# 64x64-tiled QK and V projections, V spread over both halves of pq, and an earlier scores_s2 in the TensorE loop

A Trainium2 kernel in raw Bass, reviewed for correctness before it was run.

## The reference

~~~python
import numpy as np
import jax
import jax.numpy as jnp
def _softmax(x, axis=-1):
    return jax.nn.softmax(x, axis=axis)
def _gelu(x):
    return jax.nn.gelu(x, approximate=True)
def _silu(x):
    return jax.nn.silu(x)
def _sigmoid(x):
    return jax.nn.sigmoid(x)
def _layernorm(x, axis=-1, eps=1e-05):
    m = jnp.mean(x, axis=axis, keepdims=True)
    v = jnp.var(x, axis=axis, keepdims=True)
    return (x - m) / jnp.sqrt(v + eps)
def _scatter_add(tgt, idx, src, axis=0):
    return tgt.at[idx].add(src)
def _segment_sum(src, seg, n):
    return jax.ops.segment_sum(src, seg, n)
kernel_name = 'mk_conv_seq_d1_conv_nhwc128_r4_9134ee'
def setup_inputs(seed: int=0):
    np.random.seed(seed)
    _w = jnp.asarray
    def _rec_inputs():
        import jax
        import jax.numpy as jnp
        _gk = jax.random.key(seed)
        x = -0.000125 + 0.9999 * jax.random.normal(jax.random.fold_in(_gk, 1), (8, 16, 128, 32), jnp.float32)
        return x
    x = _rec_inputs()
    def _L0_conv_setup():
        import jax, jax.numpy as jnp
        import numpy as np
        DIM, HEADS = (32, 4)
        WH, WW = (4, 32)
        SH, SW = (2, 2)
        H, W, B = (16, 128, 8)
        N = WH * WW
        HD = DIM // HEADS
        SCALE = HD ** (-0.5)
        NHW, NWW = (H // WH, W // WW)
        NWIN = NHW * NWW
        def _rel_pos_index():
            coords = np.stack(np.meshgrid(np.arange(WH), np.arange(WW), indexing='ij'))
            flat = coords.reshape(2, -1)
            rel = (flat[:, :, None] - flat[:, None, :]).transpose(1, 2, 0)
            rel[:, :, 0] += WH - 1
            rel[:, :, 1] += WW - 1
            rel[:, :, 0] *= 2 * WW - 1
            return rel.sum(-1)
        def _attn_mask():
            img = np.zeros((H, W))
            cnt = 0
            for h in (slice(0, -WH), slice(-WH, -SH), slice(-SH, None)):
                for w in (slice(0, -WW), slice(-WW, -SW), slice(-SW, None)):
                    img[h, w] = cnt
                    cnt += 1
            mw = img.reshape(NHW, WH, NWW, WW).transpose(0, 2, 1, 3).reshape(-1, N)
            diff = mw[:, None, :] - mw[:, :, None]
            return np.where(diff != 0, -100.0, 0.0).astype(np.float32)
        _RPI = _rel_pos_index()
        _MASK = _attn_mask()
        def _layernorm(x, g, b):
            m = jnp.mean(x, axis=-1, keepdims=True)
            v = jnp.mean(jnp.square(x - m), axis=-1, keepdims=True)
            return (x - m) * jax.lax.rsqrt(v + 1e-05) * g + b
        key = jax.random.key(seed)
        ks = jax.random.split(key, 6)
        s = 0.02
        return {'x': jax.random.normal(ks[0], (B, H, W, DIM), jnp.float32), 'g1': jnp.ones((DIM,), jnp.float32), 'b1': jnp.zeros((DIM,), jnp.float32), 'qkv_w': jax.random.normal(ks[1], (DIM, 3 * DIM), jnp.float32) * s, 'qkv_b': jnp.zeros((3 * DIM,), jnp.float32), 'rpb': jax.random.normal(ks[2], ((2 * WH - 1) * (2 * WW - 1), HEADS), jnp.float32) * s, 'proj_w': jax.random.normal(ks[3], (DIM, DIM), jnp.float32) * s, 'proj_b': jnp.zeros((DIM,), jnp.float32), 'g2': jnp.ones((DIM,), jnp.float32), 'b2': jnp.zeros((DIM,), jnp.float32), 'fc1_w': jax.random.normal(ks[4], (DIM, 4 * DIM), jnp.float32) * s, 'fc1_b': jnp.zeros((4 * DIM,), jnp.float32), 'fc2_w': jax.random.normal(ks[5], (4 * DIM, DIM), jnp.float32) * s, 'fc2_b': jnp.zeros((DIM,), jnp.float32)}
    _L0_conv_all = _L0_conv_setup()
    _L0_conv_in = {k: v for k, v in _L0_conv_all.items() if k in ('g1', 'b1', 'qkv_w', 'qkv_b', 'rpb', 'proj_w', 'proj_b', 'g2', 'b2', 'fc1_w', 'fc1_b', 'fc2_w', 'fc2_b')}
    del _L0_conv_all
    return {'x': x, 'L0_conv_g1': _L0_conv_in['g1'], 'L0_conv_b1': _L0_conv_in['b1'], 'L0_conv_qkv_w': _L0_conv_in['qkv_w'], 'L0_conv_qkv_b': _L0_conv_in['qkv_b'], 'L0_conv_rpb': _L0_conv_in['rpb'], 'L0_conv_proj_w': _L0_conv_in['proj_w'], 'L0_conv_proj_b': _L0_conv_in['proj_b'], 'L0_conv_g2': _L0_conv_in['g2'], 'L0_conv_b2': _L0_conv_in['b2'], 'L0_conv_fc1_w': _L0_conv_in['fc1_w'], 'L0_conv_fc1_b': _L0_conv_in['fc1_b'], 'L0_conv_fc2_w': _L0_conv_in['fc2_w'], 'L0_conv_fc2_b': _L0_conv_in['fc2_b']}
def reference(x, L0_conv_g1, L0_conv_b1, L0_conv_qkv_w, L0_conv_qkv_b, L0_conv_rpb, L0_conv_proj_w, L0_conv_proj_b, L0_conv_g2, L0_conv_b2, L0_conv_fc1_w, L0_conv_fc1_b, L0_conv_fc2_w, L0_conv_fc2_b):
    import jax
    import jax.numpy as jnp
    def _L0_conv_ref(x, g1, b1, qkv_w, qkv_b, rpb, proj_w, proj_b, g2, b2, fc1_w, fc1_b, fc2_w, fc2_b):
        import jax, jax.numpy as jnp
        import numpy as np
        DIM, HEADS = (32, 4)
        WH, WW = (4, 32)
        SH, SW = (2, 2)
        H, W, B = (16, 128, 8)
        N = WH * WW
        HD = DIM // HEADS
        SCALE = HD ** (-0.5)
        NHW, NWW = (H // WH, W // WW)
        NWIN = NHW * NWW
        def _rel_pos_index():
            coords = np.stack(np.meshgrid(np.arange(WH), np.arange(WW), indexing='ij'))
            flat = coords.reshape(2, -1)
            rel = (flat[:, :, None] - flat[:, None, :]).transpose(1, 2, 0)
            rel[:, :, 0] += WH - 1
            rel[:, :, 1] += WW - 1
            rel[:, :, 0] *= 2 * WW - 1
            return rel.sum(-1)
        def _attn_mask():
            img = np.zeros((H, W))
            cnt = 0
            for h in (slice(0, -WH), slice(-WH, -SH), slice(-SH, None)):
                for w in (slice(0, -WW), slice(-WW, -SW), slice(-SW, None)):
                    img[h, w] = cnt
                    cnt += 1
            mw = img.reshape(NHW, WH, NWW, WW).transpose(0, 2, 1, 3).reshape(-1, N)
            diff = mw[:, None, :] - mw[:, :, None]
            return np.where(diff != 0, -100.0, 0.0).astype(np.float32)
        _RPI = _rel_pos_index()
        _MASK = _attn_mask()
        def _layernorm(x, g, b):
            m = jnp.mean(x, axis=-1, keepdims=True)
            v = jnp.mean(jnp.square(x - m), axis=-1, keepdims=True)
            return (x - m) * jax.lax.rsqrt(v + 1e-05) * g + b
        mask = jnp.asarray(_MASK)
        y = _layernorm(x, g1, b1)
        y = jnp.roll(y, (-SH, -SW), axis=(1, 2))
        xw = y.reshape(B, NHW, WH, NWW, WW, DIM).transpose(0, 1, 3, 2, 4, 5)
        xw = xw.reshape(B * NWIN, N, DIM)
        qkv = (xw @ qkv_w + qkv_b).reshape(B * NWIN, N, 3, HEADS, HD)
        qkv = qkv.transpose(2, 0, 3, 1, 4)
        q, k, v = (qkv[0] * SCALE, qkv[1], qkv[2])
        attn = jnp.einsum('bhid,bhjd->bhij', q, k)
        bias = rpb[_RPI.reshape(-1)].reshape(N, N, HEADS).transpose(2, 0, 1)
        attn = attn + bias[None]
        attn = attn.reshape(B, NWIN, HEADS, N, N) + mask[None, :, None]
        attn = jax.nn.softmax(attn.reshape(B * NWIN, HEADS, N, N), axis=-1)
        o = jnp.einsum('bhij,bhjd->bhid', attn, v)
        o = o.transpose(0, 2, 1, 3).reshape(B * NWIN, N, DIM)
        o = o @ proj_w + proj_b
        o = o.reshape(B, NHW, NWW, WH, WW, DIM).transpose(0, 1, 3, 2, 4, 5)
        o = o.reshape(B, H, W, DIM)
        o = jnp.roll(o, (SH, SW), axis=(1, 2))
        x = x + o
        z = _layernorm(x, g2, b2)
        z = jax.nn.gelu(z @ fc1_w + fc1_b, approximate=False) @ fc2_w + fc2_b
        return x + z
    def _gn(v, G=32, eps=1e-05):
        B_, H_, W_, C_ = v.shape
        g = v.reshape(B_, H_, W_, G, C_ // G)
        m = jnp.mean(g, axis=(1, 2, 4), keepdims=True)
        s = jnp.var(g, axis=(1, 2, 4), keepdims=True)
        return ((g - m) / jnp.sqrt(s + eps)).reshape(v.shape)
    def _ln_c(v, eps=1e-06):
        m = jnp.mean(v, axis=-1, keepdims=True)
        s = jnp.var(v, axis=-1, keepdims=True)
        return (v - m) / jnp.sqrt(s + eps)
    def _ln_t(v, eps=1e-05):
        m = jnp.mean(v, axis=-1, keepdims=True)
        s = jnp.var(v, axis=-1, keepdims=True)
        return (v - m) / jnp.sqrt(s + eps)
    def _to_tokens(v):
        B_, H_, W_, C_ = v.shape
        return v.reshape(B_, H_ * W_, C_)
    def _from_tokens(t, like):
        return t.reshape(like.shape)
    x = _L0_conv_ref(x, L0_conv_g1, L0_conv_b1, L0_conv_qkv_w, L0_conv_qkv_b, L0_conv_rpb, L0_conv_proj_w, L0_conv_proj_b, L0_conv_g2, L0_conv_b2, L0_conv_fc1_w, L0_conv_fc1_b, L0_conv_fc2_w, L0_conv_fc2_b)
    return x
_drawn_inputs = setup_inputs
def setup_inputs(seed=0):
    import zlib
    import numpy as np
    out = dict(_drawn_inputs(seed))
    spreads = {'L0_conv_g1': (1.0, 0.6),
     'L0_conv_b1': (0.0, 0.8),
     'L0_conv_qkv_b': (0.0, 0.738),
     'L0_conv_proj_b': (0.0, 0.1),
     'L0_conv_g2': (1.0, 0.6),
     'L0_conv_b2': (0.0, 0.8),
     'L0_conv_fc1_b': (0.0, 0.592),
     'L0_conv_fc2_b': (0.0, 0.1)}
    factors = {'L0_conv_qkv_w': 8.0,
     'L0_conv_rpb': 8.0,
     'L0_conv_proj_w': 6.383,
     'L0_conv_fc1_w': 4.332,
     'L0_conv_fc2_w': 3.306}
    for name, (base, spread) in spreads.items():
        noise = np.random.default_rng([zlib.crc32(name.encode()), seed]).standard_normal(out[name].shape)
        drawn = base * np.exp(spread * noise) if base else spread * noise
        out[name] = jnp.asarray(drawn.astype(out[name].dtype))
    for name, factor in factors.items():
        out[name] = (out[name] * factor).astype(out[name].dtype)
    return out
~~~

## The kernel before

This version passed the check below.

Parts that the change does not touch are left out, as marked.

~~~python
from contextlib import ExitStack
import concourse.bass as bass
from concourse import mybir
B, H, W, C = 8, 16, 128, 32
HEADS, HD = 4, 8
WH, WW, SHIFT = 4, 32, 2
TOK = WH * WW
GW = W // WW
NG = H // WH
WPI = GW * NG
F = 4 * C
IMG = WPI * C
SCALE = HD ** -0.5
EPS = 1e-5
SLOT_PARTS = ((0, 0, 0, 1, 2, 1), (2, 1, 0, 0, 0, 1))
HIGH, MID, LOW = 0, 1, 2
AUX = 6
NBUF = 3
ROW = GW * 2 * NG * TOK
PAIRS = B * WPI // 2
PPI = WPI // 2
GROUPS = PAIRS // 2
OCTETS = PAIRS // 4
LEAD = 4
AV_LAG = 2
NPROB = 4
_WIDTHS = dict(g1=1, b1=1, qkb=1, qks=1, colscale=128, wqk=128, ident=128, id3=32,
# ... lines 28 to 32 left out
NPCOL = _at
PSPLIT = PCOL["g2"][0]
def swin_kernel(nc, x, params, rel_i_in, rel_j_in, aux_in, scratch, rel_scratch, out):
    fp32, bf16 = mybir.dt.float32, mybir.dt.bfloat16
    ALU, ACT, AX = mybir.AluOpType, mybir.ActivationFunctionType, mybir.AxisListType
    with ExitStack() as ctx:
        def sb(name, shape, dt=fp32):
            return ctx.enter_context(nc.sbuf_tensor(name, shape, dt))
        def sem(name):
            return ctx.enter_context(nc.semaphore(name))
        def two(name):
            return [sem(name + "0"), sem(name + "1")]
        X = sb("X", [128, B * IMG])
# ... lines 46 to 94 left out
        def psum(name, cols):
            return ctx.enter_context(nc.psum_tensor(name, [128, cols], fp32))
# ... lines 97 to 153 left out
        def gather_first(eng, part, qk):
            eng.wait_ge(d_scr[part], 16)
            eng.wait_ge((zero_q, zero_k)[qk][0], 1)
            for s in range(6):
                if SLOT_PARTS[qk][s] == part:
                    dst = (q_rows, k_rows)[qk][s:128:8, 0, :].rearrange("p (a n) -> p a n", n=512)
                    src = scratch[0, part].rearrange("u a k e n -> k e (u a) n")[qk]
                    eng.dma_start(dst[:, 4:8], src[:, 4:8]).then_inc(d_first, 16)
        def window_rows(P_, hh, wi):
            at = ((P_ % PPI // 2 * 2 + hh) * NG + 2 * (P_ % 2) + wi) * TOK
            return slice(at, at + TOK)
        def gathered(n):
            return 16 * (13 * (n // NBUF) + (12 if n % NBUF else 0))
        def gather(eng, n, part, qk):
            eng.wait_ge(d_scr[part], 16 * (n + 1))
            if n >= NBUF:
                eng.wait_ge(s2_done, PPI * (n - NBUF + 1))
            else:
                eng.wait_ge((zero_q, zero_k)[qk][n], 1)
            for s in range(6):
                if SLOT_PARTS[qk][s] == part:
                    dst = (q_rows, k_rows)[qk][s:128:8, n % NBUF, :].rearrange("p (a n) -> p a n", n=512)
                    src = scratch[n % 2, part].rearrange("u a k e n -> k e (u a) n")[qk]
                    eng.dma_start(dst, src).then_inc(d_qk[n % NBUF], 16)
        FIRST = -LEAD
        @block.sync
        def _(sp):
# ... lines 181 to 209 left out
            def clear_max(n):
                sp.wait_ge(s2_done, PPI * (n - NBUF + 1))
                dst = q_rows[AUX:128:32, n % NBUF, :].bitcast(fp32)
                sp.dma_start(dst, aux_in[0, 0:1, :].to_broadcast([4, ROW // 2])).then_inc(d_qk[n % NBUF], 16)
            def send_max(k):
                b, wx = k // GW, k % GW
# ... lines 216 to 279 left out
        def _(pool):
# ... lines 281 to 283 left out
            def values_home(i):
                pool.memset(va[:, i], 0.0).then_inc(va_ready, 1)
                pool.wait_ge(va_ready, 2 * i + 1)
                pool.memset(va[:, i, 16:].rearrange("p (n c) -> p n c", c=32)[:, :, HD:HD + 1],
# ... lines 288 to 399 left out
        def _(dve):
# ... lines 401 to 428 left out
            def scale(t):
# ... lines 430 to 433 left out
                dve.tensor_tensor(per_window(yn[:, i, :]), per_window(xc[:, i, :]),
                                  rstd[:, i, :].unsqueeze(2).to_broadcast([128, WPI, C]),
                                  ALU.mult).then_inc(yn_done[i], 1)
            def remainder(n, i, src):
                if n > 1:
                    dve.wait_ge(lo_done, low_parts(n - 1, i))
# ... lines 440 to 442 left out
                u = slot(n, i)
                dve.scalar_tensor_tensor(rest[:, u, :], src, qk_bias[:], parts[:, n % 2, HIGH, u, :],
                                         ALU.add, ALU.subtract).then_inc(rest_done, 1)
            def row_max(j):
# ... lines 447 to 449 left out
                dve.wait_ge(s1_done, j + 1)
                dst = negm[:, k % 2].rearrange("p (a g) -> p a g", g=NG)[:, :, 2 * (j % 2):2 * (j % 2) + 2]
                dve.tensor_reduce(dst, first_home(j)[:].rearrange("p (a u n) -> p a u n", u=2, n=TOK), AX.X, ALU.max,
                                  negate=True).then_inc(max_done, 1)
            def middle_max(k):
                dve.wait_ge(mhi_done, k + 1)
                after(dve, d_m[k % 2], 32 * (k // 2))
                dve.tensor_tensor(m_mid[:, k % 2, :], Q1[0:16, 0:TOK], m_hi[:, k % 2, :],
                                  ALU.subtract).then_inc(mmid_done, 1)
            def normalize(q):
                dve.wait_ge(otok_done, q + 1)
                o = pch[:].rearrange("p (n c) -> p n c", c=16)
                after(dve, on_done, q)
                dve.reciprocal(rec[:].unsqueeze(2), o[:, :, HD:HD + 1]).then_inc(rec_done, 1)
                dve.wait_ge(rec_done, q + 1)
                dve.tensor_tensor(onorm[:].rearrange("p (n d) -> p n d", d=HD), o[:, :, 0:HD],
                                  rec[:].unsqueeze(2).to_broadcast([128, 32, HD]), ALU.mult).then_inc(on_done, 1)
            def add_attention(q):
                dve.wait_ge(proj_done, q + 1)
                dve.wait_ge(xpb_done, q // 2 + 1)
                xs = img(q // 2).rearrange("p (g t c) -> p t g c", g=NG, t=GW)[:, 2 * (q % 2):2 * (q % 2) + 2]
                dve.tensor_tensor(xs, xs, pch[:, 0:256].rearrange("p (t g c) -> p t g c", t=2, g=NG),
                                  ALU.add).then_inc(x2_done, 1)
            def mlp_tokens(m, lo=0, hi=512):
# ... lines 474 to 493 left out
            dve.wait_ge(d_par[0], 16)
            dve.tensor_tensor(wqk_c[:], P("wqk"), P("colscale"), ALU.mult).then_inc(w_ready, 1)
            dve.wait_ge(w_ready, 1)
            dve.tensor_scalar(wqk[:], wqk_c[:], P("g1"), None, ALU.mult).then_inc(w_ready, 1)
            variances(first_norm(0))
            dve.wait_ge(d_x[1], 16)
# ... lines 500 to 509 left out
            dve.tensor_copy(b1wide[:], P("b1").to_broadcast([128, 128])).then_inc(w_ready, 1)
            dve.tensor_scalar(wv[:], P("wv"), P("g1"), None, ALU.mult).then_inc(w_ready, 1)
            dve.tensor_scalar(w1[:], P("w1"), P("g2"), None, ALU.mult).then_inc(w_ready, 1)
            dve.wait_ge(d_x[2], 16)
# ... lines 514 to 520 left out
            dve.wait_ge(b_ps, 2)
            dve.tensor_scalar(v_bias[:], Q0[:, 0:128], P("vb"), None, ALU.add).then_inc(b_ready, 1)
            dve.wait_ge(mid_done, 1)
            dve.wait_ge(rest_done, 1)
            dve.tensor_tensor(parts[:, 0, LOW, 0, :], rest[:, 0, :], parts[:, 0, MID, 0, :], ALU.subtract) \
                .then_inc(lo_first, 1)
            dve.tensor_tensor(f_bias[:], Q0[:, 128:129], P("fc1b"), ALU.add).then_inc(b_ready, 1)
            dve.wait_ge(pb_ps, 1)
            dve.tensor_tensor(pb[:], Q0[:, 256:256 + C], P("pb"), ALU.add).then_inc(pb_ready, 1)
            dve.wait_ge(sel_done, 1)
            dve.tensor_copy(k_rows[:, 0, 0:1024], ps2[:]).then_inc(k_first, 1)
# ... lines 532 to 545 left out
            def copy_onT(q):
                dve.wait_ge(onTp_done, q + 1)
                dve.wait_ge(proj_done, q)
                dve.tensor_copy(onT[:], pch[:, 0:256]).then_inc(onT_done, 1)
            for p in range(PAIRS):
                b, s = p // PPI, p % PPI
                n = b + 2
                if p % 4 == 0 and 0 <= (p - 8) // 4 < OCTETS:
# ... lines 554 to 559 left out
                if p >= 0 and n < B and s in (1, 3):
                    remainder(n, s // 2, (Q1, Q0)[s // 2])
                if s == 6 and 0 <= b - 2 < B - 2:
                    channels_second(b - 2)
# ... lines 564 to 572 left out
                if p % 2 == 0 and 0 <= (p + 2) // 2 < GROUPS:
                    middle_max((p + 2) // 2)
                if 0 <= p < PAIRS - LEAD:
                    row_max(p + LEAD)
                if s == 4 and b == B - 1:
# ... lines 578 to 600 left out
                    channels_second(B - 1)
                if m == B - 3:
                    dve.wait_ge(xmb_done, B)
                    dve.transpose(xT[:], img(B - 1)).then_inc(xT_done, 1)
            after(dve, d_out[(B - 1) % 2], 16 * ((B - 1) // 2))
            for half in range(2):
                lo, hi = 256 * half, 256 * (half + 1)
                dve.wait_ge(fc2_done, B + half)
                dve.transpose(res[:, (B - 1) % 2, lo:hi], mlp_home(B - 1, lo)[:, lo:hi]).then_inc(res_done, 1)
        @block.scalar
        def _(act):
            def square(t):
                i, seq = t
                act.wait_ge(xc_done[i], seq + 1)
                after(act, vsum_done[i], seq)
                act.activation(sq[:, i, :], xc[:, i, :], ACT.Square).then_inc(sq_done[i], 1)
            def copy_yT(n, src):
                i, seq = first_norm(n)
                act.wait_ge(yTp_done[i], seq + 1)
                after(act, vp_done, n - 1)
                act.activation(yT[:, n % 2, :], src, ACT.Copy).then_inc(yT_done, 1)
            def high_part(n, i, src):
                act.wait_ge(qk_done, n + 1)
                after(act, d_scr[HIGH], 16 * (n - 1))
                act.activation(parts[:, n % 2, HIGH, slot(n, i), :], src, ACT.Identity,
                               bias=qk_bias[:]).then_inc(hi_done, 1)
            def middle_part(n, i):
                act.wait_ge(rest_done, 2 * n + i + 1)
                after(act, d_scr[MID], 16 * (n - 1))
                act.activation(parts[:, n % 2, MID, slot(n, i), :], rest[:, slot(n, i), :], ACT.Copy).then_inc(mid_done, 1)
            def values(n):
                act.wait_ge(vp_done, n + 1)
                after(act, av_done, PPI * (n - 1))
                act.activation(va[:, n % 2, 16:].rearrange("p (n c) -> p n c", c=32)[:, :, 0:HD],
                               Q0.rearrange("p (n c) -> p n c", c=HD), ACT.Copy).then_inc(va_done, 1)
            def high_max(k):
                act.wait_ge(mT_done, k + 1)
                after(act, d_m[k % 2], 32 * (k // 2))
                act.activation(m_hi[:, k % 2, :], Q1[0:16, 0:TOK], ACT.Copy).then_inc(mhi_done, 1)
            def exponential(j):
                act.wait_ge(s2_done, j + 1)
                after(act, av_done, j - NPROB + 1)
                act.activation(prob[:, j % NPROB, :], ps2[:], ACT.Exp).then_inc(exp_done, 1)
            def gelu(m, half):
                act.wait_ge(fc1_done, 2 * m + half + 1)
                after(act, fc2_done, m - 1)
                act.activation(hT[m % 2][:, 1024 * half:1024 * (half + 1)], FC1[(2 * m + half) % 3][:], ACT.Gelu,
                               bias=f_bias[:]).then_inc(gelu_done, 1)
            act.dma_start(par[:, 0:PSPLIT], params[:, 0:PSPLIT]).then_inc(d_par[0], 16)
            act.wait_ge(zero_ready, 1)
            act.activation(k_rows[:, 1, :].bitcast(fp32), zero[:].to_broadcast([128, ROW // 2]),
                           ACT.Copy).then_inc(zero_k[1], 1)
            act.activation(q_rows[:, 1, :].bitcast(fp32), zero[:].to_broadcast([128, ROW // 2]),
                           ACT.Copy).then_inc(zero_q[1], 1)
            square(first_norm(0))
            act.wait_ge(d_par[0], 16)
            act.activation(ident_b[:], P("ident"), ACT.Copy).then_inc(ident_ready, 1)
            square(first_norm(1))
            act.wait_ge(d_par[1], 16)
            act.activation(id3_b[:], P("id3"), ACT.Copy).then_inc(ident_ready, 1)
            act.wait_ge(d_relraw, 16)
            act.activation(rel_parts[:, HIGH, :], rel_raw, ACT.Copy).then_inc(relj_hi, 1)
            copy_yT(0, Q0)
            act.wait_ge(relj_rest, 1)
            act.activation(rel_parts[:, MID, :], rel_rest, ACT.Copy).then_inc(relj_mid, 1)
            act.wait_ge(d_reli, 16)
            act.activation(rel_i[:].rearrange("p e h n -> p (e h n)"), prob[:, 0, 0:512],
                           ACT.Copy).then_inc(reli_ready, 1)
            act.wait_ge(b_ready, 1)
            high_part(0, 0, pch[:])
            high_part(0, 1, pav[:])
            middle_part(0, 0)
            copy_yT(1, Q1)
            middle_part(0, 1)
            act.wait_ge(sel_done, 1)
            act.activation(q_rows[:, 0, 0:1024], ps1[:], ACT.Copy).then_inc(q_first, 1)
            act.wait_ge(sel_done, 2)
            act.activation(k_rows[:, 0, 1536:2048], pav[:], ACT.Copy).then_inc(k_last, 1)
            act.activation(q_rows[:, 0, 1024:2048], pq[:], ACT.Copy).then_inc(q_first, 1)
            square(first_norm(2))
            gather_first(act, MID, 0)
            gather_first(act, MID, 1)
            for p in range(FIRST, PAIRS):
                b, s = p // PPI, p % PPI
                n = b + 2
                if p >= 0 and n < B:
                    if s == 0:
                        copy_yT(n, Q0)
                    if s == 1:
                        high_part(n, 0, Q1)
                    if s == 2:
                        high_part(n, 1, Q0)
                if p % 4 == 3 and 0 <= (p - 7) // 4 < OCTETS:
                    q = (p - 7) // 4
                    act.wait_ge(onTp_done, q + 1)
                    after(act, proj_done, q)
                    act.activation(onT[:], pch[:, 0:256], ACT.Copy).then_inc(onT_done, 1)
                if s == 5 and 1 <= b + 1 < B:
                    if b == 0:
                        act.wait_ge(va_ready, 4)
                    values(b + 1)
                if p % 4 == 1 and 0 <= (p - 5) // 4 < OCTETS:
                    q = (p - 5) // 4
                    act.wait_ge(av_done, 4 * q + 4)
                    after(act, otok_done, q)
                    act.activation(oT[:], pav[:], ACT.Copy).then_inc(oT_done, 1)
                if p % 2 == 0 and 0 <= (p + 2) // 2 < GROUPS:
                    high_max((p + 2) // 2)
                if 0 <= p < PAIRS:
                    exponential(p)
                if p == 0:
                    gather(act, 1, MID, 1)
                if p >= 0 and n < B and s in (1, 3):
                    middle_part(n, s // 2)
                if p == -1:
                    act.wait_ge(va_ready, 2)
                    values(0)
                    high_part(1, 0, pav[:])
                    high_part(1, 1, pch[:])
                    middle_part(1, 0)
                    middle_part(1, 1)
                if s == 3 and 3 <= b + 3 < B:
                    square(first_norm(b + 3))
                if s == 5 and 0 <= b - 1 < B - 2:
                    square(second_norm(b - 1))
            for m in range(B):
                gelu(m, 0)
                if m < B - 1:
                    gelu(m, 1)
            act.wait_ge(fc1_done, 2 * B)
            for lo in (0, 256):
                dst = hT[(B - 1) % 2][:, 1024:2048].rearrange("p (w n) -> p w n", n=512)[:, :, lo:lo + 256]
                src = FC1[(2 * B - 1) % 3][:].rearrange("p (w n) -> p w n", n=512)[:, :, lo:lo + 256]
                act.activation(dst, src, ACT.Gelu, bias=f_bias[:]).then_inc(gelu_done, 1)
        @block.tensor
        def _(pe):
            def transpose_first(n, dst):
                i, seq = first_norm(n)
                pe.wait_ge(yn_done[i], seq + 1)
                for g in range(NG):
                    mm = pe.transpose(dst[:, 128 * g:128 * (g + 1)], yn[:, i, 128 * g:128 * (g + 1)], P("ident"))
                mm.then_inc(yTp_done[i], 1)
            def project_qk(n, banks):
                pe.wait_ge(yT_done, n + 1)
                for u in range(2):
                    mm = pe.matmul(banks[u], wqk[64 * u:64 * (u + 1), :], yT[64 * u:64 * (u + 1), n % 2, :],
                                   start=True, stop=True)
                mm.then_inc(qk_done, 1)
            def project_v(n):
                for g in range(NG):
                    mm = pe.matmul(Q0[:, 128 * g:128 * (g + 1)], yT[:, n % 2, 128 * g:128 * (g + 1)], wv[:],
                                   start=True, stop=True)
                mm.then_inc(vp_done, 1)
            def transpose_max(k):
                pe.wait_ge(max_done, 2 * k + 2)
                if k:
                    pe.wait_ge(mmid_done, k)
                if k % 4 == 2 and 2 <= (k + 2) // 4 + 1 < B:
                    pe.wait_ge(rest_done, 2 * ((k + 2) // 4 + 1) + 1)
                else:
                    pe.wait_ge(yT_done, 2)
                pe.transpose(Q1[0:16, 0:TOK], negm[:, k % 2, :], P("ident")).then_inc(mT_done, 1)
            def bias_s1(j):
                home = first_home(j)
                if j < 2:
                    pe.wait_ge(q_first, 1)
                    pe.wait_ge(k_first, 1)
                elif j < LEAD:
                    after(pe, max_done, j - 1)
                else:
                    pe.wait_ge(max_done, j)
                for c in range(2):
                    for e in range(2):
                        pe.matmul(home[64 * c:64 * (c + 1), 512 * e:512 * (e + 1)],
                                  ident_b[64 * e:64 * (e + 1), 64 * e:64 * (e + 1)],
                                  rel_i[64 * e:64 * (e + 1), c].unsqueeze(2).to_broadcast([64, 2, 2, TOK]),
                                  start=True, stop=False)
            def scores_s1(j):
                b, home = j // PPI, first_home(j)
                if j == 2:
                    pe.wait_ge(q_first, 2)
                    pe.wait_ge(k_first, 2)
                    pe.wait_ge(k_last, 1)
                if j == 4:
                    pe.wait_ge(d_first, 192)
                if j == (0 if b else 4) + PPI * b and b < NBUF:
                    pe.wait_ge(d_aux[b], 32)
                if j % PPI == 0 and b:
                    pe.wait_ge(d_qk[b % NBUF], gathered(b))
                for hh in range(2):
                    for wi in range(2):
                        rows = window_rows(j, hh, wi)
                        at = 256 * hh + 128 * wi
                        for c in range(2):
                            half = slice(rows.start + 64 * c, rows.start + 64 * (c + 1))
                            for e in range(2):
                                mm = pe.matmul(home[64 * c:64 * (c + 1), 512 * e + at:512 * e + at + TOK],
                                               q_rows[64 * e:64 * e + 64, b % NBUF, half],
                                               k_rows[64 * e:64 * e + 64, b % NBUF, rows],
                                               start=False, stop=hh == 1 and wi == 1)
                mm.then_inc(s1_done, 1)
            def bias_s2(j):
                if j == 0:
# ... lines 804 to 807 left out
                for e in range(2):
                    for c in range(GW):
                        pe.matmul(ps2[32 * c:32 * (c + 1), 512 * e:512 * (e + 1)], id3_b[0:96, :],
                                  rel_j[0:96, c, e].unsqueeze(2).to_broadcast([96, 2, 2, TOK]),
                                  start=True, stop=False)
            def scores_s2(j):
                b, k = j // PPI, j // 2
                if j % 2 == 0:
                    pe.wait_ge(d_m[k % 2], 32 * (k // 2 + 1))
                for hh in range(2):
                    for wi in range(2):
                        rows = window_rows(j, hh, wi)
                        at = 256 * hh + 128 * wi
                        for c in range(2):
                            half = slice(rows.start + 64 * c, rows.start + 64 * (c + 1))
                            for e in range(2):
                                mm = pe.matmul(ps2[64 * c:64 * (c + 1), 512 * e + at:512 * e + at + TOK],
                                               k_rows[64 * e:64 * e + 64, b % NBUF, half],
                                               q_rows[64 * e:64 * e + 64, b % NBUF, rows],
                                               start=False, stop=hh == 1 and wi == 1)
                mm.then_inc(s2_done, 1)
            def weighted_values(j):
                b = j // PPI
                if j % PPI == 0:
                    pe.wait_ge(va_done, b + 1)
                if j % 4 == 0:
                    after(pe, oT_done, j // 4)
                if j == 0:
                    pe.wait_ge(rest_done, 4)
                pe.wait_ge(exp_done, j + 1)
                for wi in range(2):
                    g, wx = 2 * (j % 2) + wi, j % PPI // 2
                    for h in range(HEADS):
                        at = 16 * (1 - wi) + ((g * GW + wx) * HEADS + h) * 32
                        src = (h % 2) * 512 + (h // 2) * 256 + wi * 128
                        mm = pe.matmul(pav[32 * h:32 * (h + 1), 128 * (j % 4):128 * (j % 4 + 1)],
                                       va[:, b % 2, at:at + 32], prob[:, j % NPROB, src:src + 128],
                                       start=wi == 0, stop=wi == 1)
                mm.then_inc(av_done, 1)
            def fc1(m):
                pe.wait_ge(yT2_done, m + 1)
                if m == 0:
                    pe.wait_ge(max_done, PAIRS)
                    pe.wait_ge(mmid_done, GROUPS)
                    pe.wait_ge(va_done, B)
                else:
                    pe.wait_ge(gelu_done, 2 * m - 1)
                if m == 1:
                    pe.wait_ge(exp_done, PAIRS)
                for wx in range(GW):
                    bank = FC1[(2 * m + wx // 2) % 3][:, 512 * (wx % 2):512 * (wx % 2 + 1)]
                    mm = pe.matmul(bank, w1[32 * wx:32 * (wx + 1), :], yT2[32 * wx:32 * (wx + 1), m, :], start=True,
                                   stop=True)
                    if wx % 2 == 1:
                        mm.then_inc(fc1_done, 1)
            def fc2_last():
                pe.wait_ge(xT_done, 1)
                for lo in (0, 256):
                    pe.matmul(mlp_home(B - 1, lo)[:, lo:lo + 256], P("ident"), xT[:, lo:lo + 256], start=True, stop=False)
                for half in range(2):
                    lo, hi = 256 * half, 256 * (half + 1)
                    pe.wait_ge(gelu_done, 2 * B + half)
                    for wx in range(GW):
                        mm = pe.matmul(mlp_home(B - 1, lo)[32 * wx:32 * (wx + 1), lo:hi], P("w2"),
                                       hT[(B - 1) % 2][:, 512 * wx + lo:512 * wx + hi], start=False, stop=True)
                    mm.then_inc(fc2_done, 1)
            def fc2(m):
                pe.wait_ge(gelu_done, 2 * m + (2 if m < B - 1 else 0))
# ... lines 876 to 884 left out
                for lo, hi in parts_of:
                    for wx in range(GW):
                        mm = pe.matmul(mlp_home(m, lo)[32 * wx:32 * (wx + 1), lo:hi], P("w2"),
                                       hT[m % 2][:, 512 * wx + lo:512 * wx + hi], start=True, stop=True)
                    mm.then_inc(fc2_done, 1)
            pe.wait_ge(w_ready, 1)
            mm = pe.matmul(ps1[:, 0:1], wqk_c[0:64, :], P("b1")[0:64, :], start=True, stop=True)
            mm.then_inc(b_ps, 1)
            def keep_busy(count, home):
                for _ in range(count):
                    pe.matmul(home, P("ident"), P("ident"), start=True, stop=True)
            def select_rows(blocks, homes, spare=0):
                for part in (3, HIGH, MID, LOW):
                    if spare and part == LOW:
                        pe.wait_ge(yT_done, 2)
                        keep_busy(spare, Q1[:, 0:128])
                    if part < 3:
                        pe.wait_ge((hi_done, mid_done, lo_first)[part], 1)
                    for qk in range(2):
                        for i, a in enumerate(blocks):
                            rows = slice(32 * a, 32 * a + 32)
                            src = aux_first[rows, :] if part == 3 else parts[rows, 0, part, 0, :]
                            mm = pe.matmul(homes[qk][i], sel[rows, qk, part, :], src, start=part == 3, stop=part == LOW)
                mm.then_inc(sel_done, 1)
            keep_busy(10, ps2[:, 0:128])
            transpose_first(0, Q0)
            keep_busy(2, Q1[:, 0:128])
            pe.wait_ge(w_ready, 2)
            project_qk(0, (pch[:], pav[:]))
            pe.wait_ge(w_ready, 4)
            pe.wait_ge(b_ready, 1)
            pe.wait_ge(yT_done, 1)
            pe.matmul(Q0[:, 0:128], P("wv"), b1wide[:], start=True, stop=True)
            pe.matmul(Q0[:, 128:129], P("w1")[0:32, :], P("b2")[0:32, :], start=True, stop=True).then_inc(b_ps, 1)
            transpose_first(1, Q1)
            pe.wait_ge(sel_ready, 8)
            pe.wait_ge(d_aux_first, 16)
            select_rows((0, 1), ((ps1[:, 0:512], ps1[:, 512:1024]), (ps2[:, 0:512], ps2[:, 512:1024])), spare=1)
            pe.wait_ge(b_ready, 3)
            pe.matmul(Q0[:, 256:256 + C], v_bias[:], P("wpb"), start=True, stop=True).then_inc(pb_ps, 1)
            keep_busy(2, Q1[:, 0:128])
            pe.wait_ge(pb_ready, 1)
            pe.wait_ge(yT_done, 2)
            pe.wait_ge(hi_done, 2)
            pe.wait_ge(rest_done, 2)
            select_rows((2, 3), ((Q0, Q1), (pch[:], pav[:])))
            pe.wait_ge(reli_ready, 1)
            pe.wait_ge(ident_ready, 1)
            def tokens_first(q):
                pe.wait_ge(oT_done, q + 1)
                after(pe, x2_done, q)
                for u in range(4):
                    mm = pe.transpose(pch[:, 128 * u:128 * (u + 1)], oT[:, 128 * u:128 * (u + 1)], P("ident"))
                mm.then_inc(otok_done, 1)
            def channels_first(q):
                pe.wait_ge(on_done, q + 1)
                for t in range(2):
                    mm = pe.transpose(pch[:, 128 * t:128 * (t + 1)], onorm[:, 128 * t:128 * (t + 1)], P("ident"))
                mm.then_inc(onTp_done, 1)
            def project_out(q):
                pe.wait_ge(onT_done, q + 1)
                for t in range(2):
                    mm = pe.matmul(pch[:, 128 * t:128 * (t + 1)], onT[:, 128 * t:128 * (t + 1)], P("wp"),
                                   start=True, stop=True)
                mm.then_inc(proj_done, 1)
            for p in range(FIRST, PAIRS):
                b, s = p // PPI, p % PPI
                n = b + 2
                if p % 4 == 3 and 0 <= (p - 7) // 4 < OCTETS:
                    channels_first((p - 7) // 4)
                if p % 4 == 0 and 0 <= (p - 8) // 4 < OCTETS:
                    project_out((p - 8) // 4)
                if p >= 0 and n < B:
                    if s == 0 and b:
                        pe.wait_ge(va_done, n - 1)
                        transpose_first(n, Q0)
                    if s == 1:
                        pe.wait_ge(mmid_done, (p - 1 + 2) // 2 + 1)
                        project_qk(n, (Q0, Q1))
                if p % 4 == 2 and 0 <= (p - 6) // 4 < OCTETS:
                    tokens_first((p - 6) // 4)
                if s == 5 and 1 <= b + 1 < B:
                    if n < B:
                        pe.wait_ge(rest_done, 2 * n + 2)
                    project_v(b + 1)
                if p < 0:
                    bias_s1(p + LEAD)
                    scores_s1(p + LEAD)
                if p == -3:
                    pe.wait_ge(q_first, 2)
                    keep_busy(3, Q0[:, 0:128])
                if p == -1:
                    project_v(0)
                if 0 <= p - AV_LAG < PAIRS:
                    weighted_values(p - AV_LAG)
                if 0 <= p < PAIRS:
                    bias_s2(p)
                if p % 2 == 0 and 0 <= (p + 2) // 2 < GROUPS:
                    transpose_max((p + 2) // 2)
                if p == -2:
                    pe.wait_ge(k_first, 2)
                    pe.wait_ge(k_last, 1)
                    project_qk(1, (pch[:], pav[:]))
                if 0 <= p < PAIRS - LEAD:
                    bias_s1(p + LEAD)
                if p == 0:
                    pe.wait_ge(va_done, n - 1)
                    transpose_first(n, Q0)
                if 0 <= p < PAIRS:
                    scores_s2(p)
                if 0 <= p < PAIRS - LEAD:
                    scores_s1(p + LEAD)
                if p == PAIRS - 2:
                    fc1(0)
            project_out(OCTETS - 2)
            weighted_values(PAIRS - 2)
            weighted_values(PAIRS - 1)
            tokens_first(OCTETS - 1)
            fc1(1)
            channels_first(OCTETS - 1)
            fc2(0)
            project_out(OCTETS - 1)
            fc1(2)
            fc2(1)
            for m in range(3, B):
                fc1(m)
                fc2(m - 1)
            fc2(B - 1)
def _to_tokens(x):
    import numpy as np
    x = np.roll(x, (-SHIFT, -SHIFT), axis=(1, 2))
    x = x.reshape(B, NG, WH, GW, WW, C).transpose(2, 4, 0, 1, 3, 5)
    return np.ascontiguousarray(x.reshape(TOK, B * IMG))
def _from_tokens(y):
    import numpy as np
    y = y.reshape(WH, WW, B, NG, GW, C).transpose(2, 3, 0, 4, 1, 5).reshape(B, H, W, C)
    return np.ascontiguousarray(np.roll(y, (SHIFT, SHIFT), axis=(1, 2)))
def _pack(p):
    import numpy as np
    a = np.zeros((128, NPCOL), np.float32)
    def put(name, v):
        lo, hi = PCOL[name]
        a[:, lo:hi] = v
# ... lines 1028 to 1030 left out
    for n, k in (("g1", "g1"), ("b1", "b1"), ("g2", "g2"), ("b2", "b2")):
        put(n, np.tile(p[k], GW)[:, None])
    put("fc1b", p["fc1_b"][:, None])
    scale = np.tile(np.repeat([SCALE, 1.0], 16), 4).astype(np.float32)
    put("qks", scale[:, None])
    put("colscale", scale[None, :])
    put("vb", np.tile(p["qkv_b"][2 * C:], GW)[:, None])
# ... lines 1038 to 1040 left out
    put("w1", np.tile(p["fc1_w"], (GW, 1)))
    put("w2", p["fc2_w"])
    put("id3", np.tile(np.eye(32, dtype=np.float32), (4, 1)))
    wqk, wv, wp, qkb = part("wqk"), part("wv"), part("wp"), part("qkb")
    part("wpb")[0:C] = p["proj_w"]
    for hh in range(2):
        heads = [2 * hh + e for e in range(2)]
        for qk in range(2):
            cols = np.concatenate([C * qk + HD * h + np.arange(HD) for h in heads])
            for wx in range(GW):
                at = 64 * (wx % 2) + 32 * hh + 16 * qk
                wqk[C * wx:C * (wx + 1), at:at + 16] = p["qkv_w"][:, cols]
                qkb[at:at + 16, 0] = p["qkv_b"][cols]
    for wx in range(GW):
        wv[C * wx:C * (wx + 1), C * wx:C * (wx + 1)] = p["qkv_w"][:, 2 * C:]
    for gp in range(2):
        for h in range(HEADS):
            for wi in range(2):
                at, g = 64 * gp + 16 * h + 8 * wi, 2 * gp + wi
                wp[at:at + HD, C * g:C * (g + 1)] = p["proj_w"][HD * h:HD * (h + 1)]
    return a
def _rel(rpb):
# ... lines 1063 to 1070 left out
def _aux():
    import numpy as np
    y, xx = np.divmod(np.arange(TOK), WW)
    below, right = y >= WH - SHIFT, xx >= WW - SHIFT
    q = np.zeros((16, GW, 2, NG, TOK), np.float32)
    k = np.zeros((16, GW, 2, NG, TOK), np.float32)
    for wx in range(GW):
        for g in range(NG):
            region = 2 * (below & (g == NG - 1)) + (right & (wx == GW - 1))
            for e in range(2):
                k[8 * e, wx, :, g] = 1.0
                k[8 * e + 4, wx, :, g] = 1.0
                for i, d in enumerate((1, 2, 3, 5)):
                    q[8 * e + d, wx, :, g] = (region == i)[None, :]
                    k[8 * e + d, wx, :, g] = -100.0 * (region != i)[None, :]
    both = np.stack([q, k]).reshape(2, 16, ROW)
    bits = both.view(np.uint32) >> 16
    packed = bits[..., 0::2] | (bits[..., 1::2] << 16)
    return np.ascontiguousarray(packed.astype(np.uint32)).view(np.float32)
def kernel(**inputs):
# ... lines 1091 to 1097 left out
    ins = [nc.dram_tensor(k, v.shape, mybir.dt.float32, kind="ExternalInput").ap() for k, v in arrays.items()]
    scratch = nc.dram_tensor("slots", (2, 3, 2, 4, 2, 16, 512), mybir.dt.bfloat16, kind="Internal").ap()
    out = nc.dram_tensor("y_tok", (TOK, B * IMG), mybir.dt.float32, kind="ExternalOutput").ap()
    rel_scratch = nc.dram_tensor("bias_parts", (3, 32, GW, 512), mybir.dt.bfloat16, kind="Internal").ap()
# ... lines 1102 to 1105 left out
~~~

## The change

The change runs the QK and V projections as 64x64 array tiles, so that the two row halves of the array work side by side on different PSUM banks. Because `wv` is block diagonal, each row half needs only its own 64x64 block, and V now lands in 256 columns of `Q0` and 256 of `Q1`. `values`, the `va` offsets in `weighted_values` and the waits around `Q1` follow the new layout. `scores_s2` also moves ahead of `bias_s1`, so that the exponential can start sooner.

~~~diff
--- before.py
+++ after.py
@@ -630,10 +630,11 @@
                 act.activation(parts[:, n % 2, MID, slot(n, i), :], rest[:, slot(n, i), :], ACT.Copy).then_inc(mid_done, 1)
             def values(n):
                 act.wait_ge(vp_done, n + 1)
                 after(act, av_done, PPI * (n - 1))
-                act.activation(va[:, n % 2, 16:].rearrange("p (n c) -> p n c", c=32)[:, :, 0:HD],
-                               Q0.rearrange("p (n c) -> p n c", c=HD), ACT.Copy).then_inc(va_done, 1)
+                dst = va[:, n % 2, 16:].rearrange("p (u i c) -> p u i c", u=2, c=32)[:, :, :, 0:HD]
+                src = pq[:].rearrange("p (u x) -> p u x", u=2)[:, :, 0:256].rearrange("p u (i c) -> p u i c", c=HD)
+                act.activation(dst, src, ACT.Copy).then_inc(va_done, 1)
             def high_max(k):
                 act.wait_ge(mT_done, k + 1)
                 after(act, d_m[k % 2], 32 * (k // 2))
                 act.activation(m_hi[:, k % 2, :], Q1[0:16, 0:TOK], ACT.Copy).then_inc(mhi_done, 1)
@@ -741,21 +742,28 @@
                     mm = pe.transpose(dst[:, 128 * g:128 * (g + 1)], yn[:, i, 128 * g:128 * (g + 1)], P("ident"))
                 mm.then_inc(yTp_done[i], 1)
             def project_qk(n, banks):
                 pe.wait_ge(yT_done, n + 1)
-                for u in range(2):
-                    mm = pe.matmul(banks[u], wqk[64 * u:64 * (u + 1), :], yT[64 * u:64 * (u + 1), n % 2, :],
-                                   start=True, stop=True)
+                for c in range(2):
+                    for u in range(2):
+                        rows, cols = slice(64 * u, 64 * (u + 1)), slice(64 * c, 64 * (c + 1))
+                        mm = pe.matmul(banks[u][cols, :], wqk[rows, cols], yT[rows, n % 2, :], start=True, stop=True)
                 mm.then_inc(qk_done, 1)
             def project_v(n):
+                pe.wait_ge(mmid_done, max(PPI * n - 3, 1) // 2 + 1)
                 for g in range(NG):
-                    mm = pe.matmul(Q0[:, 128 * g:128 * (g + 1)], yT[:, n % 2, 128 * g:128 * (g + 1)], wv[:],
-                                   start=True, stop=True)
+                    for c in range(2):
+                        at = 128 * g + 64 * c
+                        for u in range(2):
+                            rows = slice(64 * u, 64 * (u + 1))
+                            mm = pe.matmul((Q0, Q1)[u][64 * c:64 * (c + 1), 64 * g:64 * (g + 1)],
+                                           yT[rows, n % 2, at:at + 64], wv[rows, rows], start=True, stop=True)
                 mm.then_inc(vp_done, 1)
             def transpose_max(k):
                 pe.wait_ge(max_done, 2 * k + 2)
                 if k:
                     pe.wait_ge(mmid_done, k)
+                    pe.wait_ge(va_done, min((2 * k - 2 - 5) // PPI + 2, B))
                 if k % 4 == 2 and 2 <= (k + 2) // 4 + 1 < B:
                     pe.wait_ge(rest_done, 2 * ((k + 2) // 4 + 1) + 1)
                 else:
                     pe.wait_ge(yT_done, 2)
@@ -837,9 +845,9 @@
                 pe.wait_ge(exp_done, j + 1)
                 for wi in range(2):
                     g, wx = 2 * (j % 2) + wi, j % PPI // 2
                     for h in range(HEADS):
-                        at = 16 * (1 - wi) + ((g * GW + wx) * HEADS + h) * 32
+                        at = 16 * (1 - wi) + (((wx // 2 * NG + g) * 2 + wx % 2) * HEADS + h) * 32
                         src = (h % 2) * 512 + (h // 2) * 256 + wi * 128
                         mm = pe.matmul(pav[32 * h:32 * (h + 1), 128 * (j % 4):128 * (j % 4 + 1)],
                                        va[:, b % 2, at:at + 32], prob[:, j % NPROB, src:src + 128],
                                        start=wi == 0, stop=wi == 1)
@@ -984,15 +992,15 @@
                 if p == -2:
                     pe.wait_ge(k_first, 2)
                     pe.wait_ge(k_last, 1)
                     project_qk(1, (pch[:], pav[:]))
+                if 0 <= p < PAIRS:
+                    scores_s2(p)
                 if 0 <= p < PAIRS - LEAD:
                     bias_s1(p + LEAD)
                 if p == 0:
                     pe.wait_ge(va_done, n - 1)
                     transpose_first(n, Q0)
-                if 0 <= p < PAIRS:
-                    scores_s2(p)
                 if 0 <= p < PAIRS - LEAD:
                     scores_s1(p + LEAD)
                 if p == PAIRS - 2:
                     fc1(0)
~~~

## The check

The check is the build for the chip, then a run in the instruction-level simulator with its race detector on. The run must end, and the outputs must be finite and agree with the reference within bounds. The ways it can end:

A. it passes
B. a data race: two accesses to the same memory (SBUF, PSUM or DRAM) that nothing orders, a PSUM bank conflict among them
C. a semaphore race: a wait that different increments can meet, or an increment or clear that is not ordered with a wait and can change what the wait sees
D. deadlock or hang: instructions wait on each other for ever, whether the build finds the cycle, the simulator stops, or the run times out
E. NaN or inf turns up in an output or on the way
F. wrong values: finite, but they differ from the reference by more than the check allows
G. a read of memory that was never written or still holds another tile's data, or an access out of bounds
H. the build refuses the kernel: no space, an operand or instruction that the hardware rules do not allow, or a check of the builder such as low-precision accumulation
I. the chip stops the program with an error

## The review, before the run

The largest risk is `Q1`. Until now V used only `Q0`. `Q1[0:16, 0:TOK]` belonged to the row-max path: `transpose_max` writes it, then `high_max` (ScalarE) and `middle_max` (VectorE) read it. `project_v` now writes `Q1[64c:64c+64, 64g:64g+64]`. For c=0 and g=0,1 that covers the same 16 partitions and 128 columns, so two orders are needed.

**V before the next max transpose.** `transpose_max(k)` runs at p=2k-2 and waits for `va_done >= min((2k-7)//8 + 2, B)`.
- k=1 (p=0) needs 1.
- k=4 (p=6) needs 1//8+2 = 2, which is `values(1)`.
- k=31 needs 8.

Each count matches the number of `project_v` calls issued by then. This direction is safe.

**Max readers before V.** `project_v(n)` waits for `mmid_done >= max(PPI * n - 3, 1) // 2 + 1`.
- n=0 (p=-1): the wait is 1, and the only earlier transpose is k=0. Correct.
- n=1 (p=5): the wait is 5//2+1 = 3. Transposes were issued at p=-2, 0, 2 and 4, so k=0..3, and the last reader raises `mmid_done` to 4.
- In general p=8n-3: the last transpose is k=4n-1 at p=8n-4, so 4n is needed and the wait is 4n-1.

`transpose_max(4n-1)` has already waited for `mmid_done >= 4n-1`, so for n>=1 the new wait adds nothing. `project_qk` uses `(p - 1 + 2) // 2 + 1`; with p=8n-3 that form gives 4n.

Other waits that might close the gap:
- `rest_done >= 2 * n + 2` with the loop's n=b+2 comes from `remainder` at s=3. VectorE runs that one trip before `middle_max(4n-1)` at s=4.
- `bias_s1(p+4)` at p=8n-4 waits for `max_done >= 8n`. That is `row_max(8n-1)`, which VectorE runs at p=8n-5.
- `scores_s2(8n-4)` waits for `d_m` of group 4n-2, so it proves only `middle_max(4n-2)`.
- `weighted_values(8n-6)` waits for an exponential that ScalarE issues before `high_max(4n-1)`.
- `scores_s1` waits at an image start for the gather, which does not depend on this group's max.

None orders `high_max(4n-1)` or `middle_max(4n-1)` before the matmuls of `project_v(n)`. PE issues `scores_s2`, `bias_s1` and `scores_s1` in between, which gives time but no order. The PSUM page of the Trainium skill says a TensorE write and a ScalarE or VectorE read in one bank and quadrant collide, so this is a bank hazard as well as a write after read. It recurs for n=1..7, first at p=5.

**Layout.** Safe. V for (wx, g, h) sits in half wx//2 at column 64g+32(wx%2)+8h. `values` maps it to block 32(wx//2)+8g+4(wx%2)+h, and `weighted_values` computes the same index. The ones and zero columns of `va` are the same in every block.

**project_qk.** Safe. It splits output columns only. Each row half keeps its own bank, so two row tiles never write one bank. `start=True` clears only the written quadrants.

**wv blocks.** Safe. `wv[rows, rows]` holds two complete 32x32 blocks, and the off-diagonal blocks were zero. Stationary and moving operands start on the same partition.

**values operands.** Safe. The read spans two banks, as `exponential` already does, and the pattern has three free dimensions.

**Q0 reuse.** Safe. `transpose_first` still waits for `va_done >= n-1`, and `fc1(0)` waits for `va_done >= B`.

**Moved scores_s2.** Its `d_m` input comes from `middle_max(p//2)` in VectorE trip p-2, so no cycle arises.

**project_v(0).** It now needs `middle_max(0)`, which sits in VectorE's omitted prologue. A cycle needs that call to follow a `remainder(1, ...)`, whose high part follows `values(0)` on ScalarE. That order is unlikely.

Least trusted line: `pe.wait_ge(mmid_done, max(PPI * n - 3, 1) // 2 + 1)`.

A 9%, B 82%, C 2%, D 3%, E 0.5%, F 2%, G 0.5%, H 1%, I 0%.
Forecast: B.

## The result

The version failed with a data race.

~~~text
PsumBankConflict: PSUM bank conflict (core 0): PE WRITE(pq) and the earlier Activation READ(pq) both use PSUM bank 5, partitions 0-31, and nothing orders them: the earlier instruction is Activation instruction #45 and engine PE is only synchronized with Activation instructions through #42. Two engines may not access one 2048-byte PSUM bank within the same 32-partition quadrant at the same time, reads included and whether or not their bytes overlap (here partitions 0-15 on Activation and 0-63 on PE): the bank is one single-ported RAM per partition and the hardware does not arbitrate. On trn2 the NEFF runs to completion and NRT reports TRAINIUM_NC_ERROR_TYPE_PSUM_COLLISION (NRT_EXEC_COMPLETED_WITH_ERR, code 1004), a colliding read can return corrupted data and a colliding Activation or DVE write is mostly dropped; measured for every pairing of a PE write, an Activation read or write and a DVE read or write in one block, clean across quadrants and across banks. Order the two with a semaphore wait, or put them on different banks. (neuron-cc's scheduler fences such pairs, in a pass concourse does not run; Tile serializes the accesses to each PSUM bank.)
Prior Instruction I-1559 : ACT Activation wait:S[d_m1]>=32 out=[dt.bfloat16@m_hi_set+128:[[256, 16], [1, 128]]] in=[dt.float32@pq_set+512:[[1024, 16], [1, 128]], 0, 1, 0] func=ActivationFunctionType.Copy  update:S[mhi_done]++1
Current Instruction I-2589 :  PE Matmult out=[dt.float32@pq_set+512:[[1024, 64], [1, 64]]] in=[dt.float32@wv_s_set+8256:[[128, 64], [1, 64]], dt.float32@yT_set+66048:[[1024, 64], [1, 64]]] start_tensor_calc=True stop_tensor_calc=True tile_size=(64, 64) tile_position=(64, 0) 
~~~

## The repair

A later version passed the same check. Against the failing version:

~~~diff
--- before.py
+++ after.py
@@ -743,32 +743,32 @@
                 mm.then_inc(yTp_done[i], 1)
             def project_qk(n, banks):
                 pe.wait_ge(yT_done, n + 1)
                 for c in range(2):
                     for u in range(2):
                         rows, cols = slice(64 * u, 64 * (u + 1)), slice(64 * c, 64 * (c + 1))
                         mm = pe.matmul(banks[u][cols, :], wqk[rows, cols], yT[rows, n % 2, :], start=True, stop=True)
                 mm.then_inc(qk_done, 1)
             def project_v(n):
-                pe.wait_ge(mmid_done, max(PPI * n - 3, 1) // 2 + 1)
+                pe.wait_ge(mmid_done, max(PPI * n // 2, 1))
                 for g in range(NG):
                     for c in range(2):
                         at = 128 * g + 64 * c
                         for u in range(2):
                             rows = slice(64 * u, 64 * (u + 1))
                             mm = pe.matmul((Q0, Q1)[u][64 * c:64 * (c + 1), 64 * g:64 * (g + 1)],
                                            yT[rows, n % 2, at:at + 64], wv[rows, rows], start=True, stop=True)
                 mm.then_inc(vp_done, 1)
             def transpose_max(k):
                 pe.wait_ge(max_done, 2 * k + 2)
                 if k:
                     pe.wait_ge(mmid_done, k)
-                    pe.wait_ge(va_done, min((2 * k - 2 - 5) // PPI + 2, B))
+                    pe.wait_ge(va_done, min((2 * k + 1) // PPI + 1, B))
                 if k % 4 == 2 and 2 <= (k + 2) // 4 + 1 < B:
                     pe.wait_ge(rest_done, 2 * ((k + 2) // 4 + 1) + 1)
                 else:
                     pe.wait_ge(yT_done, 2)
                 pe.transpose(Q1[0:16, 0:TOK], negm[:, k % 2, :], P("ident")).then_inc(mT_done, 1)
             def bias_s1(j):
                 home = first_home(j)
                 if j < 2:
                     pe.wait_ge(q_first, 1)
~~~

## Which parts matter

Each of these was run through the same check:

- only the part of the repair at lines 752 to 752 (from `pe.wait_ge(mmid_done, max(PPI * n - 3, 1) // 2 + 1)`) of the failing version: passed the check
- only the part of the repair at lines 765 to 765 (from `pe.wait_ge(va_done, min((2 * k - 2 - 5) // PPI + 2, B))`) of the failing version: failed with a data race, as before

## Why

The fault is the count in the first line of `project_v(n)`:

`pe.wait_ge(mmid_done, max(PPI * n - 3, 1) // 2 + 1)`

V now writes `Q1` as well as `Q0`. `Q1[0:16, 0:TOK]` also holds the row maxima that `transpose_max(k)` writes and that `high_max(k)` on ScalarE and `middle_max(k)` on VectorE read. The wait has to hold PE back until the readers of the last transpose are finished.

**The count.** `PPI` is 8.
- For n >= 1, `project_v(n)` is issued at p = 8n-3.
- `transpose_max((p + 2) // 2)` is issued at even p. The last one before `project_v(n)` is therefore at p = 8n-4, with k = 4n-1.
- `middle_max(4n-1)` raises `mmid_done` to 4n, so the wait must ask for 4n.
- The line asks for (8n-3)//2 + 1 = 4n-1.

For n=1 this is 3 where 4 is needed. `transpose_max(3)` has already made PE wait for `mmid_done >= 3`, so the new wait adds nothing there. For n=0 the line gives 1, which is right, because only `transpose_max(0)` precedes it.

**The message fits n=1.**
- The prior instruction writes `m_hi` with `wait:S[d_m1]>=32`. In `high_max(k)` that means k odd and k // 2 = 1, so k=3.
- The matmul reads `yT_set+66048`. With 1024 elements per row this is partition 64, column 512, so n is odd, u=1 and the token offset is 0.
- Its output, `pq_set+512`, is the start of `Q1`, and `tile_position=(64, 0)` agrees with u=1, c=0.

So the first matmul into `Q1` of `project_v(1)` meets `high_max(3)`, on Activation instruction #45. PE was synchronized only through #42. The two do not merely share the bank: columns 0-63 on partitions 0-15 are both read and overwritten.

**The repair.** `pe.wait_ge(mmid_done, max(PPI * n // 2, 1))` gives 1 for n=0 and 4n for n >= 1. `middle_max(4n-1)` waits for `mhi_done` to reach 4n before it runs, so this one wait on VectorE also proves that `high_max(4n-1)` has finished. Both readers are then ordered before the write. This is a cure, and that line alone passed the check.

The other changed line has nothing to do with the fault. Since 2k-7 = (2k+1) - 8, `(2 * k - 2 - 5) // PPI + 2` equals `(2 * k + 1) // PPI + 1` for every k. It is the same wait written differently. Changed alone, it left the data race as before.

The report names only the ScalarE reader. That the VectorE read in `middle_max(3)` was equally unordered, and that the count falls one short for n=2..7 as well, follows from the printed code and was not run separately. Counting the ScalarE instructions as printed, DMA starts included and waits not, puts `high_max(3)` at #45 and `exponential(3)` at #42. Which wait brought PE that far is not printed; some of the waits in `bias_s2` are left out.

## On a chip

It could do harm: nothing makes PE wait for the last readers of `Q1`, so a late `high_max` or `middle_max` could read V values in place of maxima. If the accesses overlap in time, the skill's PSUM page says the hardware does not arbitrate, raises `PSUM_COLLISION` (status 1004) and can return wrong data to the reader. Whether the timing would bring them together on a chip was not shown.

## The review in hindsight

The forecast was right, and so was the place it trusted least.

The step that decided it was setting the wait against the transposes actually issued: "the last transpose is k=4n-1 at p=8n-4, so 4n is needed and the wait is 4n-1." The comparison with the wait before the call of `project_qk`, whose form gives 4n at the same trip, showed that the rounding was the error. It also saw that `transpose_max(4n-1)` had already imposed the same count, so the new wait was empty.

It then went through other waits that might have closed the gap before it called the accesses unordered. That list leaves out the octet steps on `pch`, such as `project_out`. PE issues none of them between `transpose_max(4n-1)` and `project_v(n)`, so nothing is lost for any n, but the text does not say so. The message names the predicted pair at the first predicted trip: `high_max(3)` against `project_v(1)`.

## What to carry to other kernels

When a change makes an engine write a PSUM bank that another path already uses, list the last reader on each other engine before each new write and check the wait's count against it with real trip numbers, in both directions. Floor division of an odd trip number can drop one, and, on a semaphore that is not lowered or cleared in between, a wait that the same engine has already met in its program order adds nothing. Before relying on a single wait on the last reader of a chain, check that this reader is itself ordered after the earlier readers have finished, as `middle_max` is by its wait on `mhi_done` from `high_max`.
